# A change to a kernel

A Trainium2 kernel in raw Bass. Each change is traced through the code before it is run; then its result is given, and at the end why.

## The inputs

From the reference program:

~~~python
kernel_name = 'mk_xattn_ffn_d4_seqx_r4_09db22'
~~~

The reference program's inputs, by name, type and shape:

~~~text
x: float32 [4, 512, 256]
ctx_1024: float32 [4, 64, 256]
L0_xattn_Wq: float32 [256, 256]
L0_xattn_bq: float32 [256]
L0_xattn_Wkv: float32 [256, 512]
L0_xattn_bkv: float32 [512]
L0_xattn_Wo: float32 [256, 256]
L0_xattn_bo: float32 [256]
L0_ffn_router_w: float32 [256, 8]
L0_ffn_gate_proj: float32 [8, 256, 704]
L0_ffn_up_proj: float32 [8, 256, 704]
L0_ffn_down_proj: float32 [8, 704, 256]
L1_xattn_fm_w: float32 [16, 16]
L1_xattn_fm_b: float32 [16]
L1_xattn_fc_w: float32 [256, 512]
L1_xattn_fc_b: float32 [256]
L1_ffn_w_ln1: float32 [256]
L1_ffn_w_ln2: float32 [256]
L1_ffn_W_kvd: float32 [256, 64]
L1_ffn_W_qd: float32 [256, 64]
L1_ffn_W_ku: float32 [64, 128]
L1_ffn_W_qu: float32 [64, 128]
L1_ffn_W_vu: float32 [64, 256]
L1_ffn_W_ropeq: float32 [64, 128]
L1_ffn_W_ropek: float32 [256, 128]
L1_ffn_W_o: float32 [256, 256]
L1_ffn_Wg_s: float32 [256, 256]
L1_ffn_Wu_s: float32 [256, 256]
L1_ffn_Wd_s: float32 [256, 256]
L1_ffn_Wg_r: float32 [7, 256, 256]
L1_ffn_Wu_r: float32 [7, 256, 256]
L1_ffn_Wd_r: float32 [7, 256, 256]
L1_ffn_W_router: float32 [256, 7]
L1_ffn_routing_bias: float32 [7]
L2_ffn_w_gate: float32 [704, 256]
L2_ffn_w_up: float32 [704, 256]
L2_ffn_w_down: float32 [256, 704]
L3_xattn_w_q: float32 [256, 256]
L3_xattn_b_q: float32 [256]
L3_xattn_w_k: float32 [256, 256]
L3_xattn_b_k: float32 [256]
L3_xattn_w_v: float32 [256, 256]
L3_xattn_b_v: float32 [256]
L3_xattn_w_o: float32 [256, 256]
L3_xattn_b_o: float32 [256]
L3_ffn_Wg: float32 [256, 8]
L3_ffn_W1: float32 [8, 256, 512]
L3_ffn_W2: float32 [8, 256, 512]
L3_ffn_W3: float32 [8, 512, 256]
~~~

## The kernel

This version passes the check below. Parts that the changes do not touch are left out, as marked.

~~~python
from contextlib import ExitStack
import numpy as np
import concourse.bass as bass
from concourse import mybir
ALU = mybir.AluOpType
ACT = mybir.ActivationFunctionType
F32 = mybir.dt.float32
BF16 = mybir.dt.bfloat16
I32 = mybir.dt.int32
U32 = mybir.dt.uint32
AX_X = mybir.AxisListType.X
P = 128
B, S, D = 4, 512, 256
T = B * S // P
TB = S // P
KC = D // P
L = 64
H, HD = 16, 16
HC = H // KC
SCALE = HD ** -0.5
LAT = 64
HH = HD // 2
NE = 8
TOP = 2
LN_EPS, RMS_EPS, L2_EPS = 1e-5, 1e-5, 1e-12
ROUTED = (TOP * B * S + NE * (P - 1)) // P
SLOTS = ROUTED * P
# ... lines 28 to 30 left out
def _constants():
# ... lines 32 to 54 left out
    inv = np.float32(1.0) / np.float32(10000.0) ** (np.arange(0, HH, 2, dtype=np.float32) / np.float32(HH))
# ... lines 56 to 67 left out
class Semaphores:
# ... lines 69 to 75 left out
    def __call__(self, name):
        self.made.append(self.nc.alloc_semaphore(f"{self.tag}_{name}"))
        return self.made[-1]
def bcast(ap, axis, n):
    ap = ap.unsqueeze(axis)
    shape = list(ap.shape)
    shape[axis] = n
    return ap.broadcast_to(shape)
# ... lines 84 to 87 left out
def build(nc, ctx, ins, out):
    def sb(name, shape, dt=F32):
        return ctx.enter_context(nc.sbuf_tensor(name, shape, dt))
    consts = sb("consts", [P, ins["consts"].shape[1]])
    def const(k):
        return consts[:, CONST[k][0]:CONST[k][1]]
    ident, ones = const("ident"), const("ones")
    x = sb("x", [P, T, D])
    inner = sb("inner", [P, T, D])
    xn = sb("xn", [P, T, D])
    xnT = sb("xnT", [P, KC, T * P])
    ctx_tok = sb("ctx_tok", [L, B, D])
# ... lines 100 to 105 stand in the diff
    x_rows = nc.dram_tensor("x_rows", [B * S, D], F32, kind="Internal").ap()
    y_slots = nc.dram_tensor("y_slots", [SLOTS, D], F32, kind="Internal").ap()
    RING = 16
    pool_sem = lambda n: ctx.enter_context(nc.semaphore(n))
    weights_loaded = [ctx.enter_context(nc.semaphore(f"weights_loaded{n}")) for n in range(2)]
    rows_in = [pool_sem(f"rows_in{j}") for j in range(2)]
    rows_got = [pool_sem(f"rows_got{r}") for r in range(RING)]
# ... lines 113 to 117 left out
    loads = []
# ... lines 119 to 152 left out
    w.fc1, w.bo1 = matrix("L1_xattn_fc_wT", 2 * D, D), spread("L1_xattn_fc_b", D)
    w.ln1, w.ln2 = spread("L1_ffn_w_ln1", D), spread("L1_ffn_w_ln2", D)
    w.kvd, w.qd = matrix("L1_ffn_W_kvd", D, LAT), matrix("L1_ffn_W_qd", D, LAT)
# ... lines 156 to 164 left out
    w.fm = sb("fm_diag", [P, P])
    w.fmb = sb("fm_bias", [P, 1])
    w.fm_signs = sb("fm_signs", [P, 2, P])
    w.fmb_signs = sb("fm_bias_signs", [P, 1])
    w.fmb_row = sb("fm_bias_row", [P, HD])
    with ExitStack() as st:
        sem = Semaphores(nc, st, "p")
        loaded, made, tr_done, tr_copied, prep = (sem(n) for n in (
            "loaded", "made", "tr", "trc", "prep"))
        fm_rows = st.enter_context(nc.sbuf_tensor("fm_rows", [P, HD], F32))
        tp = st.enter_context(nc.psum_tensor("ctx_tp", [P, KC, B * L], F32))
        ctx_load = st.enter_context(nc.sbuf_tensor("ctx_load", [P, B * L // P, D], F32))
        with nc.Block() as block:
            FIRST = 7
            @block.sync
            def _(sp):
# ... lines 181 to 185 left out
                sp.dma_start(w.fmb_row[:], ins["L1_xattn_fm_b"].partition_broadcast(P)).then_inc(loaded, 16)
                sp.dma_start(fm_rows[:], ins["L1_xattn_fm_wT"]).then_inc(loaded, 16)
                sp.dma_start(w.fmb[:], ins["L1_xattn_fm_b8"]).then_inc(loaded, 16)
                for dst, src in loads[0:first_loads]:
                    sp.dma_start(dst, src).then_inc(weights_loaded[0], 16)
            @block.vector
            def _(dve):
# ... lines 193 to 198 stand in the diff
                nc.vector.tensor_copy(ones_h[:], ones).then_inc(prep, 1)
                dve.wait_ge(made, 1)
                for half, sign in ((slice(0, P // 2), 1.0), (slice(P // 2, P), -1.0)):
                    for u in range(2):
                        nc.vector.tensor_scalar(w.fm_signs[:, u, half], w.fm[:, u * P // 2:(u + 1) * P // 2], sign, None, ALU.mult)
                    nc.vector.tensor_scalar(w.fmb_signs[half, :], w.fmb[half, :], sign, None, ALU.mult).then_inc(prep, 1)
                dve.wait_ge(tr_done, 1)
                nc.vector.tensor_copy(ctxT[:].rearrange("p k b l -> p k (b l)"), tp[:]).then_inc(prep, 1)
                for k in range(KC):
                    nc.vector.tensor_copy(ctxT2[:, k], bcast(tp[:, k, :].rearrange("p (b l) -> p b l", b=B), 2, 2))\
                        .then_inc(prep, 1)
            @block.tensor
            def _(pe):
                pe.wait_ge(loaded, 16 * FIRST)
                for t in range(B * L // P):
                    for k in range(KC):
                        last = nc.tensor.transpose(tp[:, k, t * P:(t + 1) * P], ctx_load[:, t, k * P:(k + 1) * P], ident)
                last.then_inc(tr_done, 1)
    def stay_busy(to, count):
        columns = to.shape[-1] // P
        for _ in range(count):
            nc.tensor.matmul(to.rearrange("p (a c) -> p a c", c=P), ident_h[:], bcast(ones_h[:], 1, columns), start=True, stop=True)
    def normalise(tag, x, xn, rms_weight=None, router=None, stats=None, stats_of_xn=None, arriving=None, early=()):
        with ExitStack() as st:
            sem = Semaphores(nc, st, tag)
            tmp = lambda n, s: st.enter_context(nc.sbuf_tensor(f"{tag}_{n}", s, F32))
            stats_done, step, rooted, xn_ready, turned, copied = (sem(n) for n in (
                "stats", "step", "root", "xn", "turned", "copied"))
            st6 = tmp("st6", [P, T, 6]) if stats is None else stats
            mean, var, dif = tmp("mean", [P, T]), tmp("var", [P, T]), tmp("dif", [P, T])
            m2, root, rstd = tmp("m2", [P, T]), tmp("root", [P, T]), tmp("rstd", [P, T])
            tp = [st.enter_context(nc.psum_tensor(f"{tag}_tp{j}", [P, KC, P], F32)) for j in range(4)]
            idle = st.enter_context(nc.psum_tensor(f"{tag}_idle", [P, S], F32))
# ... lines 232 to 236 left out
            with nc.Block() as block:
                if arriving is not None or early:
                    @block.sync
                    def _(sp):
                        if arriving is not None:
                            sp.wait_ge(*arriving)
                        for dst, source, loaded in early:
                            sp.dma_start(dst, source).then_inc(loaded, 16)
# ... lines 245 to 290 left out
                def _(act):
                    act.preload_act_table(ACT.Sqrt)
                    act.wait_ge(step, 8 if rms_weight is None else 9)
                    nc.scalar.activation(root[:], var[:], ACT.Sqrt).then_inc(rooted, 1)
                    for t in range(T if stats_of_xn is None else 0):
                        act.wait_ge(turned, t + 1)
                        nc.scalar.copy(xnT[:, :, t * P:(t + 1) * P], tp[t % 4][:]).then_inc(copied, 1)
                @block.tensor
                def _(pe):
# ... lines 300 to 313 left out
                    for t in range(T if stats_of_xn is None else 0):
                        if t >= 4:
                            pe.wait_ge(copied, t - 3)
                        pe.wait_ge(xn_ready, t + 1)
                        for k in range(KC):
                            last = nc.tensor.transpose(tp[t % 4][:, k, :], xn[:, t, k * P:(k + 1) * P], ident)
                        last.then_inc(turned, 1)
                        if router is None:
                            stay_busy(idle[:, 0:2 * P], 1)
                        if router is not None and t % TB == 1 and t > TB:
                            logits(t // TB - 1)
                    if router is not None:
# ... lines 326 to 333 stand in the diff
        QC, HQ = KC * SG, HC // SG
# ... lines 335 to 457 stand in the diff
                        last.then_inc(sc_made, 1)
                    def turn_outputs(t, j):
                        pe.wait_ge(o_done, t + 1)
                        for c in range(OC):
                            last = nc.tensor.transpose(ob[j][:, c * P:(c + 1) * P],
                                                       ho[:].rearrange("p h d -> p (h d)")[:, c * P:(c + 1) * P], ident)
                        last.then_inc(ot_made, 1)
# ... lines 465 to 471 left out
                    def project(t):
                        pe.wait_ge(ot_done, t + 1)
                        if positive(t):
                            pe.wait_ge(added, t)
                        for c in range(OC):
                            last = nc.tensor.matmul(yb[:], hoT[:, c, :], wo[:, c, :], start=(c == 0), stop=(c == OC - 1))
                        last.then_inc(y_made, 1)
# ... lines 479 to 509 left out
                        body(i)
                    body(PAIR - 1, last_pair=True)
                    turn_outputs(T - 1, 1)
                    project(T - 1)
                @block.scalar
# ... lines 515 to 526 stand in the diff
                    def copy_outputs(t, j):
                        act.wait_ge(ot_made, t + 1)
                        nc.scalar.copy(hoT[:].rearrange("p c q -> p (c q)"), ob[j][:]).then_inc(ot_done, 1)
                    def copy_probs(t, j):
                        for half in range(2):
                            act.wait_ge(pt_made, t * 2 + half + 1)
                            nc.scalar.copy(pT[:, 4 * half:4 * half + 4, :].rearrange("p r q -> p (r q)"), sc[j][:, half, :])\
# ... lines 534 to 557 left out
                def _(dve):
                    def less_maximum(t, j):
# ... lines 560 to 563 left out
                        nc.vector.tensor_tensor(pr[j][:], s3, bcast(mx[:], 2, L), ALU.subtract).then_inc(less_done, 1)
                    def sums(t, j):
# ... lines 566 to 568 left out
                        nc.vector.reciprocal(rs[j][:], sm[:]).then_inc(rec_done, 1)
                    def divide(t, j):
                        dve.wait_ge(rec_done, t + 1)
                        dve.wait_ge(o_made, t + 1)
                        nc.vector.tensor_tensor(ho[:], ob[j][:].rearrange("p (h d) -> p h d", d=VD),
# ... lines 574 to 579 stand in the diff
                        nc.vector.bn_stats(st6[:, t, :], x[:, t, :])
                    def body(i, first=False, last_pair=False):
                        t = i * 2
                        if not first:
                            divide(t - 1, 1)
                            statistics(t - 2)
# ... lines 586 to 605 left out
    def cross_attention_turned(tag, wq, wk, wv, wo, bq, bk, bv, bo, loads=()):
# ... lines 607 to 609 left out
        U = UT * P
        UNITS = T // UT
        PER_B = S // U
        PAIRS = H // 2
        assert R == 2 * HD and P == 2 * L
        with ExitStack() as st:
            sem = Semaphores(nc, st, tag)
            tmp = lambda n, s: st.enter_context(nc.sbuf_tensor(f"{tag}_{n}", s, F32))
            ps = lambda n, s: st.enter_context(nc.psum_tensor(f"{tag}_{n}", s, F32))
            kd = tmp("kd", [P, B, KC, 2, L])
            vd = tmp("vd", [P, B, PAIRS, 2, HD])
# ... lines 621 to 624 left out
            qb, ob, rb = (ps(n, [P, KC, U]) for n in ("qb", "ob", "rb"))
            sum_to, spread_to = (const(n).rearrange("p (v c) -> p v c", c=2 * HD) for n in ("sumto", "spread"))
            yb = ps("yb", [P, UT, D])
            prep = st.enter_context(ExitStack())
            tmp_p = lambda n, s: prep.enter_context(nc.sbuf_tensor(f"{tag}_{n}", s, F32))
            kT, vt = tmp_p("kT", [P, KC, B, L]), tmp_p("vt", [P, B, H, HD])
            k_made, k_done, v_made, v_done = (sem(n) for n in ("kmade", "kdone", "vmade", "vdone"))
# ... lines 632 to 646 left out
                def _(pool):
                    nc.gpsimd.memset(nm_parts[:], 0.0)
                    nc.gpsimd.tensor_copy(pick[:].rearrange("p g (a l) -> p (g a) l", l=L), bcast(const("pick"), 2, L))
                    nc.gpsimd.tensor_tensor(x[:], x[:], bcast(bo[:], 1, T), ALU.add)
# ... lines 651 to 669 left out
            qT = tmp("qT", [P, 2, KC, U])
# ... lines 671 to 673 left out
            q_made, q_done, s_made, max_done, nm_turned, nm_copied, st_made, exp_done, o_made, o_copied, sums_made, rec_done, \
                rec_spread, o_done, y_made, added, nm_split, nm_step = (sem(n) for n in (
# ... lines 676 to 680 left out
                    def _(sp):
                        for dst, src in loads:
                            sp.dma_start(dst, src).then_inc(weights_loaded[1], 16)
                        sp.wait_ge(weights_loaded[1], 16 * len(loads))
# ... lines 685 to 841 left out
                    def invert(u):
                        dve.wait_ge(sums_made, u + 1)
                        nc.vector.reciprocal(rc[:], rb[:, 0, 0:P]).then_inc(rec_done, 1)
# ... lines 845 to 850 left out
                    def add(u):
                        dve.wait_ge(y_made, u + 1)
                        nc.vector.tensor_tensor(x[:, u * UT:(u + 1) * UT, :], yb[:], x[:, u * UT:(u + 1) * UT, :], ALU.add)\
                            .then_inc(added, 1)
                    def statistics(u):
                        dve.wait_ge(added, u + 1)
                        for t in range(u * UT, (u + 1) * UT):
                            nc.vector.bn_stats(st6[:, t, :], x[:, t, :])
# ... lines 859 to 874 left out
    def latent_attention(tag, x):
# ... lines 876 to 878 left out
        SIDE = 4
        GROUPS = B * H // SIDE
        SLOTS_HELD = 4
        assert len(Q_PARTS) * HD == P
        with ExitStack() as st:
# ... lines 884 to 899 left out
            qr, kr = (weights.enter_context(nc.sbuf_tensor(f"{tag}_{n}", s, F32)) for n, s in (
# ... lines 901 to 903 left out
                def _(dve):
                    half = HH * H // 2
                    for dst, src in ((qr[:], w.ropeq[:]), *((kr[:, k, :], w.ropek[:, k, :]) for k in range(KC))):
                        nc.vector.tensor_scalar(dst[:, 0:half], src[:, half:], -1.0, None, ALU.mult)
                        nc.vector.tensor_copy(dst[:, half:], src[:, 0:half])
            with ExitStack() as s2:
                sem2 = Semaphores(nc, s2, f"{tag}p")
                ps2 = lambda n, s: s2.enter_context(nc.psum_tensor(f"{tag}p_{n}", s, F32))
# ... lines 912 to 965 left out
                    def _(act):
                        with act.Fori(0, B) as b:
                            for n in range(2):
                                act.wait_ge(lat_made, b * 2 + n + 1)
                                nc.scalar.copy(lat[n][:], lp[n][0:LAT, :]).then_inc(lat_done, 1)
                            act.wait_ge(v_made, b + 1)
                            nc.scalar.copy(va[:, bass.ts(b, TB), :, :].rearrange("p t h d -> p t (h d)"), vp[:])\
                                .then_inc(v_done, 1)
# ... lines 974 to 1015 left out
                    def _(pool):
                        with pool.Fori(0, B) as b:
                            for n, (both, done) in enumerate(((sin_k, k_done), (sin_q, q_done))):
                                pool.wait_ge(both, b + 2)
                                pool.wait_ge(split_done[n], b * 2 + 1)
                                nc.gpsimd.tensor_tensor(whole[n], t1[n], t2[n], ALU.add).then_inc(done, 1)
# ... lines 1022 to 1042 left out
            TILE = P // SIDE
# ... lines 1044 to 1050 left out
            with ExitStack() as s2:
                sem2 = Semaphores(nc, s2, f"{tag}a")
                ps2 = lambda n, s: s2.enter_context(nc.psum_tensor(f"{tag}a_{n}", s, F32))
# ... lines 1054 to 1084 left out
                with nc.Block() as block:
# ... lines 1086 to 1121 left out
                        def invert(o):
                            dve.wait_ge(sums_in, (o + 1) * 16)
                            nc.vector.reciprocal(rc[:], sums[:]).then_inc(rec_done, 1)
# ... lines 1125 to 1129 left out
                        def add(t):
                            dve.wait_ge(out_made, t + 1)
                            nc.vector.tensor_tensor(x[:, t, :], bank[t % 3][:, 0:D], x[:, t, :], ALU.add).then_inc(added, 1)
                            if t:
                                statistics(t - 1)
                        def statistics(t):
                            dve.wait_ge(added, t + 1)
                            nc.vector.bn_stats(st6[:, t, :], x[:, t, :])
# ... lines 1138 to 1230 left out
                    def _(pe):
# ... lines 1232 to 1295 left out
                        def project(t):
                            if t < 3:
                                pe.wait_ge(max_done, HEADS * TB)
                            else:
                                pe.wait_ge(added, t - 2)
                            pe.wait_ge(y_made, (t // TB + 1) * KC)
                            for k in range(KC):
                                last = nc.tensor.matmul(bank[t % 3][:, 0:D], yT[:, k, t * P:(t + 1) * P], w.o1[:, k, :],
                                                        start=(k == 0), stop=(k == KC - 1))
                            last.then_inc(out_made, 1)
                        for k in range(TB):
                            values(GROUPS - 1, k)
# ... lines 1308 to 1314 stand in the diff
        assert NB % 2 == 1
        with ExitStack() as st:
            tmp = lambda n, s, dt=F32: st.enter_context(nc.sbuf_tensor(f"{tag}_{n}", s, dt))
            wt = [tmp(f"wt{k}", [P, T]) for k in range(TOP)]
            slot = [tmp(f"slot{k}", [P, T], U32) for k in range(TOP)]
            owner = tmp("owner", [P, ROUTED], I32)
# ... lines 1321 to 1323 left out
            if shared:
                NB = (TOP * B * S + E * (P - 1)) // P
                with ExitStack() as s2:
                    kept = s2.enter_context(nc.semaphore(f"{tag}_kept"))
# ... lines 1328 to 1332 left out
                    with ExitStack() as s3:
                        beside_route = SharedExpert(s3, f"{tag}s", *shared, F, into, fills, kept)
                        with ExitStack() as s4:
                            lp = s4.enter_context(nc.psum_tensor(f"{tag}_lp", [P, T, NE], F32))
                            normalise(f"{tag}n", x, xn, rms_weight, (lp, wr, E), st6, early=beside_route.weights)
                            route(tag, lp, E, wt, slot, owner, token, bias, x, outer, beside_route)
                    kept_blocks(tag, kept_gu, kept_d, (kept, 16 * len(fills[0] + fills[1])), F, NB, E, owner, token)
            else:
                with ExitStack() as s2:
                    lp = s2.enter_context(nc.psum_tensor(f"{tag}_lp", [P, T, NE], F32))
# ... lines 1343 to 1365 stand in the diff
                            if n >= RING:
                                pool.wait_ge(used, n - RING + 1)
                            pool.indirect_dma_start(got[:, n % RING, :], None, y_slots[0:NB * P, :], bass.IndirectOffsetOnAxis(
                                ap=slot[n % TOP][:, n // TOP:n // TOP + 1], axis=0)).then_inc(rows_got[n % RING], 16)
                    @block.sync
                    def _(sp):
                        if result is not None:
                            tiles = result.rearrange("b (t p) d -> p (b t) d", p=P)
                            STORES = ((0, 4), (4, 8), (8, 12), (12, 14), (14, 15), (15, 16))
                            for lo, hi in STORES:
                                sp.wait_ge(used, hi * TOP)
                                sp.dma_start(tiles[:, lo:hi, :], into[:, lo:hi, :]).then_inc(stored, 16)
                            sp.wait_ge(stored, 16 * len(STORES))
                    @block.vector
                    def _(dve):
                        for n in range(T * TOP):
                            t, k = n // TOP, n % TOP
                            dve.wait_ge(rows_got[n % RING], 16 * (layer * T * TOP // RING + n // RING + 1))
                            if n:
                                dve.wait_ge(used, n)
                            nc.vector.scalar_tensor_tensor(into[:, t, :], got[:, n % RING, :], wt[k][:, t:t + 1], into[:, t, :],
                                                           ALU.mult, ALU.add).then_inc(used, 1)
# ... lines 1388 to 1392 left out
    class SharedExpert:
        def __init__(self, st, tag, w_gate, w_up, w_down, F, into, fills, kept):
            self.FC, self.into, self.fills, self.kept, self.tag = F // P, into, fills, kept, tag
            FC = self.FC
            sem = Semaphores(nc, st, tag)
# ... lines 1398 to 1405 left out
        def banks(self, st):
            ps = lambda n, s: st.enter_context(nc.psum_tensor(f"{self.tag}_{n}", s, F32))
            self.gp, self.up, self.yp = ps("gp", [P, self.FC, S]), ps("up", [P, self.FC, S]), [ps(f"yp{j}", [P, 2, D]) for j in range(2)]
# ... lines 1409 to 1450 left out
        def add(self, dve, b):
            for g in range(2):
                dve.wait_ge(self.y_made, b * 2 + g + 1)
                tiles = slice(b * TB + g * 2, b * TB + g * 2 + 2)
                nc.vector.tensor_tensor(self.into[:, tiles, :], self.yp[g][:], self.into[:, tiles, :], ALU.add).then_inc(self.added, 1)
    def route(tag, lp, E, wt, slot, owner, token, bias, x, outer, beside=None, rows=None):
        NB = ROUTED
        with ExitStack() as st:
            sem = Semaphores(nc, st, f"{tag}r")
            tmp = lambda n, s, dt=F32: st.enter_context(nc.sbuf_tensor(f"{tag}r_{n}", s, dt))
            ps = lambda n, s: st.enter_context(nc.psum_tensor(f"{tag}r_{n}", s, F32))
# ... lines 1462 to 1466 left out
            cnt, over, nb, part, first = tmp("cnt", [P, NE]), tmp("over", [P, NE, T]), tmp("nb", [P, NE]), \
# ... lines 1468 to 1480 left out
            if beside is None:
                idle = ps("idle", [P, S])
# ... lines 1483 to 1667 left out
    def blocks(tag, w_gate, w_up, w_down, F, NB, experts_n, owner, token, rounds=None):
# ... lines 1669 to 1875 left out
                def _(sp):
                    for n in range(NB):
                        sp.wait_ge(y_copied, n + 1)
                        sp.dma_start(y_slots.rearrange("(n p) d -> n p d", p=P)[n], yb[n % 2][:]).then_inc(rows_out[n % 2], 16)
                    sp.wait_ge(rows_out[0], 16 * (before[0] + (NB + 1) // 2))
                    sp.wait_ge(rows_out[1], 16 * (before[1] + NB // 2))
                @block.gpsimd
                def _(pool):
                    for n in range(NB):
                        if n >= 2:
                            pool.wait_ge(x_turned, n - 1)
                        nc.gpsimd.tensor_copy(index[n % 2][:], token[:, n:n + 1]).then_inc(index_ready, 1)
                        pool.wait_ge(index_ready, n + 1)
                        nc.gpsimd.tensor_tensor(spare[:], const("place"), const("place"), ALU.add)
                        pool.indirect_dma_start(xb[n % 2][:], None, x_rows, bass.IndirectOffsetOnAxis(ap=index[n % 2][:], axis=0))\
                            .then_inc(rows_in[n % 2], 16)
# ... lines 1892 to 2001 left out
            idle = ps("idle", [P, S])
# ... lines 2003 to 2041 left out
                    def add(b):
                        for n in range(2):
                            g = b * 2 + n
                            dve.wait_ge(picked, g + 1)
                            nc.vector.tensor_tensor(x[:, g * 2:g * 2 + 2, :], yp[g % 2][:], x[:, g * 2:g * 2 + 2, :],
                                                    ALU.add).then_inc(added, 1)
# ... lines 2048 to 2109 left out
        for dst, src, n, (am, sc, rc, a, mg), result, before in jobs:
# ... lines 2111 to 2114 left out
        for am, sc, rc, a, mg, src, dst, result, before in parts:
            nc.vector.tensor_reduce(am, src, AX_X, ALU.max, apply_absolute_value=True).then_inc(done, 1)
        for j, (am, sc, rc, a, mg, src, dst, result, before) in enumerate(parts):
            after(j, 1)
            nc.vector.tensor_scalar(rc, am, SIXTH_UP, 1e-12, ALU.mult, ALU.max).then_inc(done, 1)
        for am, sc, rc, a, mg, src, dst, result, before in parts:
# ... lines 2121 to 2123 left out
        for j, (am, sc, rc, a, mg, src, dst, result, before) in enumerate(parts):
            after(j, 2)
            nc.vector.reciprocal(rc, rc).then_inc(done, 1)
        for j, (am, sc, rc, a, mg, src, dst, result, before) in enumerate(parts):
            after(j, 4)
            nc.vector.tensor_tensor(v3(a), src, bcast(rc, 2, FP4_BLOCK), ALU.mult).then_inc(done, 1)
        for j, (am, sc, rc, a, mg, src, dst, result, before) in enumerate(parts):
            after(j, 5)
            nc.vector.tensor_scalar(mg.bitcast(U32), a.bitcast(U32), EXPONENT, None, ALU.bitwise_and).then_inc(done, 1)
        for j, (am, sc, rc, a, mg, src, dst, result, before) in enumerate(parts):
            after(j, 6)
            nc.vector.tensor_scalar(mg, mg, 1.0, HALVES_OF_ONE, ALU.max, ALU.mult).then_inc(done, 1)
        for j, (am, sc, rc, a, mg, src, dst, result, before) in enumerate(parts):
            after(j, 7)
            nc.vector.tensor_tensor(a, a, mg, ALU.add).then_inc(done, 1)
        for j, (am, sc, rc, a, mg, src, dst, result, before) in enumerate(parts):
            after(j, 8)
            nc.vector.tensor_tensor(a, a, mg, ALU.subtract).then_inc(done, 1)
        for j, (am, sc, rc, a, mg, src, dst, result, before) in enumerate(parts):
# ... lines 2143 to 2146 left out
        dst, src, n, (am, sc, rc, a, mg), result, before = job
# ... lines 2148 to 2200 left out
        def banks(self, st):
            self.tp = [st.enter_context(nc.psum_tensor(f"{self.tag}_tp{k}", [P, 512], F32)) for k in range(2)]
# ... lines 2203 to 2220 left out
        def copy(self, act):
            for n, (m, parts, dst) in enumerate(self.jobs):
                act.wait_ge(self.turned, n + 1)
                nc.scalar.copy(dst, self.tp[n % 2][0:dst.shape[0], 0:dst.shape[1]]).then_inc(self.copied, 1)
    def fp4_feed_forward(tag, F, weights):
# ... lines 2226 to 2228 left out
        with ExitStack() as st:
# ... lines 2230 to 2247 left out
            with nc.Block() as block:
# ... lines 2249 to 2273 left out
                    def add(n):
                        dve.wait_ge(y_made, n + 2)
                        nc.vector.tensor_tensor(x[:, n, :], yp[:], x[:, n, :], ALU.add).then_inc(added, 1)
# ... lines 2277 to 2327 left out
                def _(pe):
# ... lines 2329 to 2361 left out
                    pe.sem_inc(added, 1)
                    pe.sem_inc(y_made, 1)
# ... lines 2364 to 2377 left out
                    turn_hidden(T - 1)
                    down(T - 2)
                    down(T - 1)
    fp4_weights = Fp4Weights("f2w", 704)
    stages = [
        lambda: (normalise("n0", x, xn, arriving=(weights_loaded[0], 16 * first_loads)),
# ... lines 2384 to 2391 stand in the diff
                         bias=w.rbias, outer=x),
        lambda: (normalise("n5", x, xn, stats=st6), nearest_context("c2")),
        lambda: (normalise("n6", x, xn), fp4_feed_forward("f2", 704, fp4_weights)),
        lambda: (normalise("n7", x, xn), cross_attention_turned("a3", w.q3, w.k3, w.v3, w.o3, w.bq3, w.bk3, w.bv3, w.bo3)),
        lambda: experts("e3", 2, x, w.router[2], ins["L3_ffn_W1"], ins["L3_ffn_W2"], ins["L3_ffn_W3"], 512,
                        result=out),
# ... lines 2398 to 2432 left out
~~~

## The check

Each version is built for the chip and then run in the instruction-level simulator with its race detector on. The run must end, and the outputs must be finite and agree with the reference within bounds. A version can fail by a data race, a semaphore race, a deadlock, NaN or inf, wrong values, a read of memory that it has not written, or a refusal by the build. The simulator fills memory that was never written with NaN and refuses most reads of bytes that still belong to an earlier tile. The race detector takes semaphore waits and drains, with what follows from them, as order. Queue order serves between TensorE's matmuls and transposes, except in the row-tile case below; on another engine it does not order a compute instruction's write after an earlier compute instruction's read, whatever the distance. It also counts as data races, when nothing orders them, two engines on one PSUM bank and 32-partition quadrant, reads included; two matmuls from different row tiles of one tiling mode into one bank and quadrant; and two Pool instructions in which different Q7 cores both read or both write the same 16 partitions, the cores being counted from each operand's start partition. A wait on an engine's compute instruction covers its earlier compute instructions. Most reads of SBUF or PSUM bytes last written under another tensor's name are refused, padding included.

## Change 1, to the kernel above

~~~diff
--- before.py
+++ after.py
@@ -100,6 +100,7 @@
     ctxT = sb("ctxT", [P, KC, B, L])
     ctxT2 = sb("ctxT2", [P, KC, B, 2, L])
     st6 = sb("stats", [P, T, 6])
+    eps = sb("eps", [P, 1])
     ident_h = sb("ident_h", [P, P], BF16)
     causal_h = sb("causal_h", [P, P], BF16)
     before_h, ones_h = sb("before_h", [P, P], BF16), sb("ones_h", [P, P], BF16)
@@ -193,6 +194,7 @@
                 dve.wait_ge(loaded, 16 * FIRST)
                 nc.vector.tensor_tensor(w.fm[:].rearrange("p (h d) -> p h d", d=HD), bcast(fm_rows[:], 1, HC),
                                         bcast(const("head8"), 2, HD), ALU.mult).then_inc(made, 1)
+                nc.vector.memset(eps[:], LN_EPS)
                 nc.vector.tensor_copy(ident_h[:], ident).then_inc(prep, 1)
                 nc.vector.tensor_copy(causal_h[:], const("causal")).then_inc(prep, 1)
                 nc.vector.tensor_copy(before_h[:], const("before")).then_inc(prep, 1)
@@ -326,8 +328,8 @@
                         logits(B - 1)
                         for b in range(B):
                             turn_logits(b)
-    def cross_attention(tag, wq, wk, wv, wo, bq, bk, bv, bo, features=False, loads=()):
-        SG = 2 if features else 1
+    def feature_attention(tag, layer, wt, slot, NB, fp4, wo, bo):
+        SG = 2
         VD = HD * SG
         OC = H * VD // P
         PAIRS = H // 2
@@ -335,123 +337,159 @@
         with ExitStack() as st:
             sem = Semaphores(nc, st, tag)
             tmp = lambda n, s: st.enter_context(nc.sbuf_tensor(f"{tag}_{n}", s, F32))
-            ps = lambda n, s: st.enter_context(nc.psum_tensor(f"{tag}_{n}", s, F32))
             kd = tmp("kd", [P, B, QC, HQ, L])
             vd = tmp("vd", [P, B, PAIRS, 2, VD])
+            prep = st.enter_context(ExitStack())
+            tmp_p = lambda n, s: prep.enter_context(nc.sbuf_tensor(f"{tag}_{n}", s, F32))
+            ps_p = lambda n, s: prep.enter_context(nc.psum_tensor(f"{tag}_{n}", s, F32))
+            kT, vt, vz = tmp_p("kT", [P, QC, B, L]), tmp_p("vt", [P, B, H, VD]), tmp_p("vz", [P, B, D])
+            moments, root, rstd = tmp_p("moments", [P, T, 2]), tmp_p("root", [P, T]), tmp_p("rstd", [P, T])
+            got = inner
+            fp4.banks(prep)
+            kp, vp = [ps_p(f"kp{c}", [P, 2, B * L]) for c in range(2)], [ps_p(f"vp{c}", [P, 2, D]) for c in range(2)]
+            tp = [ps_p(f"tp{j}", [P, KC, P]) for j in range(2)]
+            used, counted, aggregated, rooted, inverted, xn_ready, turned, copied = (sem(n) for n in (
+                "used", "cnt", "agg", "root", "inv", "xn", "turned", "copied"))
+            k_made, k_done, k_scaled, v_made, v_done, v_exp = (sem(n) for n in (
+                "kmade", "kdone", "kscaled", "vmade", "vdone", "vexp"))
+            with nc.Block() as block:
+                @block.gpsimd
+                def _(pool):
+                    for n in range(T * TOP):
+                        if n >= RING:
+                            pool.wait_ge(used, n - RING + 1)
+                        pool.indirect_dma_start(got[:, n % RING, :], None, y_slots[0:NB * P, :], bass.IndirectOffsetOnAxis(
+                            ap=slot[n % TOP][:, n // TOP:n // TOP + 1], axis=0)).then_inc(rows_got[n % RING], 16)
+                @block.tensor
+                def _(pe):
+                    for g in range(QC):
+                        last = nc.tensor.matmul(kp[g // 2][:, g % 2, :], w.fm_signs[:, g % 2, :],
+                                                ctxT[:, g // 2].rearrange("p b l -> p (b l)"), start=True, stop=True)
+                    last.then_inc(k_made, 1)
+                    for b in range(B):
+                        for k in range(KC):
+                            last = nc.tensor.matmul(vp[b // 2][:, b % 2, k * P:(k + 1) * P], ctxT2[:, k, b].rearrange("p a l -> p (a l)"),
+                                                    w.fm[:], start=True, stop=True)
+                        last.then_inc(v_made, 1)
+                    fp4.turn(pe)
+                    pe.wait_ge(k_done, KC)
+                    for t in range(T):
+                        if t % TB == 0:
+                            if t == T - TB:
+                                pe.wait_ge(used, T * TOP - 2)
+                            stay_busy(kp[0][:].rearrange("p a c -> p (a c)"), 16)
+                        pe.wait_ge(xn_ready, t + 1)
+                        if t >= 2:
+                            pe.wait_ge(copied, t - 1)
+                        for k in range(KC):
+                            last = nc.tensor.transpose(tp[t % 2][:, k, :], xn[:, t, k * P:(k + 1) * P], ident)
+                        last.then_inc(turned, 1)
+                @block.scalar
+                def _(act):
+                    act.preload_act_table(ACT.Exp)
+                    act.wait_ge(k_made, 1)
+                    for c in range(KC):
+                        nc.scalar.activation(kT[:, 2 * c:2 * c + 2].rearrange("p g b l -> p (g b l)"),
+                                             kp[c][:].rearrange("p a c -> p (a c)"), ACT.Exp,
+                                             bias=w.fmb_signs[:, 0:1]).then_inc(k_done, 1)
+                    for b in range(B):
+                        act.wait_ge(v_done, b + 1)
+                        for s in range(SG):
+                            nc.scalar.activation(vt[:, b, :, s * HD:(s + 1) * HD],
+                                                 vz[:, b, :].rearrange("p (h d) -> p h d", d=HD), ACT.Exp,
+                                                 scale=(1.0, -1.0)[s]).then_inc(v_exp, 1)
+                    act.preload_act_table(ACT.Sqrt)
+                    fp4.copy(act)
+                    for b in range(B):
+                        act.wait_ge(aggregated, (b + 1) * TB)
+                        nc.scalar.activation(root[:, b * TB:(b + 1) * TB], moments[:, b * TB:(b + 1) * TB, 1], ACT.Sqrt,
+                                             bias=eps[:, 0:1]).then_inc(rooted, 1)
+                        for t in range(b * TB, (b + 1) * TB):
+                            act.wait_ge(turned, t + 1)
+                            nc.scalar.copy(xnT[:, :, t * P:(t + 1) * P], tp[t % 2][:]).then_inc(copied, 1)
+                @block.vector
+                def _(dve):
+                    def add(t):
+                        for n in range(t * TOP, (t + 1) * TOP):
+                            dve.wait_ge(rows_got[n % RING], 16 * (layer * T * TOP // RING + n // RING + 1))
+                            if n:
+                                dve.wait_ge(used, n)
+                            nc.vector.scalar_tensor_tensor(x[:, t, :], got[:, n % RING, :], wt[n % TOP][:, t:t + 1], x[:, t, :],
+                                                           ALU.mult, ALU.add).then_inc(used, 1)
+                    def statistics(t):
+                        dve.wait_ge(used, (t + 1) * TOP)
+                        nc.vector.bn_stats(st6[:, t, :], x[:, t, :]).then_inc(counted, 1)
+                    def aggregate(t):
+                        dve.wait_ge(counted, t + 1)
+                        nc.vector.bn_aggr(moments[:, t, :], st6[:, t, :]).then_inc(aggregated, 1)
+                    def invert(b):
+                        dve.wait_ge(rooted, b + 1)
+                        nc.vector.reciprocal(rstd[:, b * TB:(b + 1) * TB], root[:, b * TB:(b + 1) * TB]).then_inc(inverted, 1)
+                    def apply(t):
+                        dve.wait_ge(inverted, t // TB + 1)
+                        nc.vector.tensor_scalar(xn[:, t, :], x[:, t, :], moments[:, t, 0:1], rstd[:, t:t + 1],
+                                                ALU.subtract, ALU.mult).then_inc(xn_ready, 1)
+                    def key(b, g):
+                        nc.vector.tensor_tensor(kd[:, b, g], bcast(kT[:, g, b, :], 1, HQ), bcast(const("head4"), 2, L), ALU.mult)
+                    def value(b):
+                        dve.wait_ge(v_exp, SG * (b + 1))
+                        nc.vector.tensor_tensor(vd[:, b], vt[:, b].rearrange("p (r a) d -> p r a d", a=2),
+                                                bcast(bcast(const("parity"), 1, PAIRS), 3, VD), ALU.mult)
+                    for b in range(B):
+                        dve.wait_ge(v_made, b + 1)
+                        nc.vector.tensor_tensor(vz[:, b, :].rearrange("p (h d) -> p h d", d=HD),
+                                                vp[b // 2][:, b % 2, :].rearrange("p (h d) -> p h d", d=HD),
+                                                bcast(w.fmb_row[:], 1, H), ALU.add).then_inc(v_done, 1)
+                    dve.wait_ge(k_done, KC)
+                    nc.vector.tensor_scalar(kT[:].rearrange("p g b l -> p (g b l)"), kT[:].rearrange("p g b l -> p (g b l)"),
+                                            D ** -0.5, None, ALU.mult).then_inc(k_scaled, 1)
+                    dve.wait_ge(k_scaled, 1)
+                    for t in range(T):
+                        add(t)
+                        if t >= 1:
+                            statistics(t - 1)
+                        if t >= 2:
+                            aggregate(t - 2)
+                        key(t // QC, t % QC)
+                        if 4 <= t < 4 + B:
+                            value(t - 4)
+                        if t % TB == 2 and t > TB:
+                            invert(t // TB - 1)
+                            for j in range(TB):
+                                apply((t // TB - 1) * TB + j)
+                    statistics(T - 1)
+                    aggregate(T - 2)
+                    aggregate(T - 1)
+                    invert(B - 1)
+                    for t in range(T - TB, T):
+                        apply(t)
+            prep.close()
+            ps = lambda n, s: st.enter_context(nc.psum_tensor(f"{tag}_{n}", s, F32))
             sc = [ps(f"sc{j}", [P, KC, HC * L]) for j in range(2)]
             ob = [ps(f"ob{j}", [P, H * VD]) for j in range(2)]
             qb, yb = ps("qb", [P, 4, P]), ps("yb", [P, D])
-            prep = st.enter_context(ExitStack())
-            tmp_p = lambda n, s: prep.enter_context(nc.sbuf_tensor(f"{tag}_{n}", s, F32))
-            kT, vt, vz = tmp_p("kT", [P, QC, B, L]), tmp_p("vt", [P, B, H, VD]), tmp_p("vz", [P, B, D])
-            k_made, k_done, k_spread, v_made, v_done, v_exp, v_spread = (sem(n) for n in (
-                "kmade", "kdone", "kspread", "vmade", "vdone", "vexp", "vspread"))
-            with nc.Block() as block:
-                @block.tensor
-                def _(pe):
-                    for g in range(QC):
-                        if features:
-                            last = nc.tensor.matmul(ob[g // 2][:, g % 2 * B * L:(g % 2 + 1) * B * L], w.fm_signs[:, g % 2, :],
-                                                    ctxT[:, g // 2].rearrange("p b l -> p (b l)"), start=True, stop=True)
-                        else:
-                            for k in range(KC):
-                                last = nc.tensor.matmul(qb[:, 2 * g:2 * g + 2, :], wk[:, k, g * P:(g + 1) * P],
-                                                        ctxT[:, k].rearrange("p b l -> p (b l)"),
-                                                        start=(k == 0), stop=(k == KC - 1))
-                    last.then_inc(k_made, 1)
-                    for b in range(B):
-                        for k in range(KC):
-                            lhs = ctxT2[:, k, b].rearrange("p a l -> p (a l)")
-                            dst = sc[b // 2][:, b % 2, 0:D]
-                            if features:
-                                last = nc.tensor.matmul(dst[:, k * P:(k + 1) * P], lhs, w.fm[:], start=True, stop=True)
-                            else:
-                                last = nc.tensor.matmul(dst, lhs, wv[:, k, :], start=(k == 0), stop=(k == KC - 1))
-                        last.then_inc(v_made, 1)
-                @block.scalar
-                def _(act):
-                    if features:
-                        act.wait_ge(k_made, 1)
-                        for c in range(KC):
-                            nc.scalar.activation(kT[:, 2 * c:2 * c + 2].rearrange("p g b l -> p (g b l)"), ob[c][:], ACT.Exp,
-                                                 bias=w.fmb_signs[:, 0:1]).then_inc(k_done, 1)
-                        for b in range(B):
-                            act.wait_ge(v_done, b + 1)
-                            for s in range(SG):
-                                nc.scalar.activation(vt[:, b, :, s * HD:(s + 1) * HD],
-                                                     vz[:, b, :].rearrange("p (h d) -> p h d", d=HD), ACT.Exp,
-                                                     scale=(1.0, -1.0)[s]).then_inc(v_exp, 1)
-                @block.gpsimd
-                def _(pool):
-                    nc.gpsimd.tensor_tensor(x[:], x[:], bcast(bo[:], 1, T), ALU.add)
-                @block.vector
-                def _(dve):
-                    if not features:
-                        dve.wait_ge(k_made, 1)
-                        for c in range(KC):
-                            nc.vector.tensor_scalar(kT[:, c].rearrange("p b l -> p (b l)"),
-                                                    qb[:, 2 * c:2 * c + 2, :].rearrange("p a t -> p (a t)"),
-                                                    bk[:, c:c + 1], SCALE, ALU.add, ALU.mult).then_inc(k_done, 1)
-                    for b in range(B):
-                        dve.wait_ge(v_made, b + 1)
-                        src = sc[b // 2][:, b % 2, 0:D]
-                        if features:
-                            nc.vector.tensor_tensor(vz[:, b, :].rearrange("p (h d) -> p h d", d=HD),
-                                                    src.rearrange("p (h d) -> p h d", d=HD),
-                                                    bcast(w.fmb_row[:], 1, H), ALU.add).then_inc(v_done, 1)
-                        else:
-                            nc.vector.tensor_tensor(vt[:, b].rearrange("p h d -> p (h d)"), src, bv[:],
-                                                    ALU.add).then_inc(v_done, 1)
-                    dve.wait_ge(k_done, KC)
-                    for b in range(B):
-                        for g in range(QC):
-                            key = bcast(kT[:, g, b, :], 1, HQ)
-                            mask = bcast(const("head4" if features else "head8"), 2, L)
-                            nc.vector.tensor_tensor(kd[:, b, g], key, mask, ALU.mult).then_inc(k_spread, 1)
-                    if features:
-                        dve.wait_ge(k_spread, B * QC)
-                        nc.vector.tensor_scalar(kd[:].rearrange("p b g h l -> p (b g h l)"),
-                                                kd[:].rearrange("p b g h l -> p (b g h l)"), D ** -0.5, None,
-                                                ALU.mult).then_inc(k_spread, 1)
-                        dve.wait_ge(v_exp, SG * B)
-                    else:
-                        dve.wait_ge(v_done, B)
-                    for b in range(B):
-                        nc.vector.tensor_tensor(vd[:, b], vt[:, b].rearrange("p (r a) d -> p r a d", a=2),
-                                                bcast(bcast(const("parity"), 1, PAIRS), 3, VD), ALU.mult)\
-                            .then_inc(v_spread, 1)
-            prep.close()
             qT = tmp("qT", [P, 2, QC, P])
             pr = [tmp(f"pr{j}", [P, H, L]) for j in range(2)]
             pT, ho, hoT = tmp("pT", [P, PAIRS, P]), tmp("ho", [P, H, VD]), tmp("hoT", [P, OC, P])
             mx, sm = tmp("mx", [P, H]), tmp("sm", [P, H])
             rs = [tmp(f"rs{j}", [P, H]) for j in range(2)]
             q_made, q_done, sc_made, max_done, less_done, exp_done, sum_done, rec_done, pt_made, pt_half, o_made, \
-                o_done, ot_made, ot_done, y_made, added = (sem(n) for n in (
-                    "q", "qd", "sc", "max", "less", "exp", "sum", "rec", "pt", "ptd", "o", "od", "ot", "otd", "y", "added"))
+                o_done, ot_made, ot_done, y_made, added, biased = (sem(n) for n in (
+                    "q", "qd", "sc", "max", "less", "exp", "sum", "rec", "pt", "ptd", "o", "od", "ot", "otd", "y", "added", "biased"))
             PAIR = T // 2
-            Q_OPS = 1 if features else KC
             with nc.Block() as block:
-                if loads:
-                    @block.sync
-                    def _(sp):
-                        for dst, src in loads:
-                            sp.dma_start(dst, src).then_inc(weights_loaded[1], 16)
-                        sp.wait_ge(weights_loaded[1], 16 * len(loads))
+                @block.gpsimd
+                def _(pool):
+                    nc.gpsimd.tensor_tensor(x[:], x[:], bcast(bo[:], 1, T), ALU.add).then_inc(biased, 1)
                 @block.tensor
                 def _(pe):
                     def queries(t):
                         for g in range(QC):
-                            if features:
-                                last = nc.tensor.matmul(qb[:, g, :], w.fm_signs[:, g % 2, :], xnT[:, g // 2, bass.ts(t, P)],
-                                                        start=True, stop=True)
-                            else:
-                                for k in range(KC):
-                                    last = nc.tensor.matmul(qb[:, g, :], wq[:, k, g * P:(g + 1) * P],
-                                                            xnT[:, k, bass.ts(t, P)], start=(k == 0), stop=(k == KC - 1))
+                            last = nc.tensor.matmul(qb[:, g, :], w.fm_signs[:, g % 2, :], xnT[:, g // 2, bass.ts(t, P)],
+                                                    start=True, stop=True)
                         last.then_inc(q_made, 1)
                     def scores(t, j, b):
-                        pe.wait_ge(q_done, (t + 1) * Q_OPS)
+                        pe.wait_ge(q_done, t + 1)
                         for g in range(QC):
                             last = nc.tensor.matmul(sc[j][:, g // SG, g % SG * HQ * L:(g % SG + 1) * HQ * L], qT[:, j, g, :],
                                                     kd[:, b, g].rearrange("p h l -> p (h l)"), start=True, stop=True)
@@ -515,12 +553,7 @@
                 def _(act):
                     def queries(t, j):
                         act.wait_ge(q_made, t + 1)
-                        if features:
-                            nc.scalar.activation(qT[:, j], qb[:], ACT.Exp, bias=w.fmb_signs[:, 0:1]).then_inc(q_done, 1)
-                        else:
-                            for c in range(KC):
-                                nc.scalar.activation(qT[:, j, c, :], qb[:, c, :], ACT.Identity, bias=bq[:, c:c + 1])\
-                                    .then_inc(q_done, 1)
+                        nc.scalar.activation(qT[:, j], qb[:], ACT.Exp, bias=w.fmb_signs[:, 0:1]).then_inc(q_done, 1)
                     def exponentials(t, j):
                         act.wait_ge(less_done, t + 1)
                         nc.scalar.activation(pr[j][:], pr[j][:], ACT.Exp).then_inc(exp_done, 1)
@@ -574,6 +607,7 @@
                                                 bcast(rs[j][:], 2, VD), ALU.mult).then_inc(o_done, 1)
                     def add(t):
                         dve.wait_ge(y_made, t + 1)
+                        dve.wait_ge(biased, 1)
                         nc.vector.tensor_tensor(x[:, t, :], yb[:], x[:, t, :], ALU.add).then_inc(added, 1)
                     def statistics(t):
                         dve.wait_ge(added, t + 1)
@@ -1308,7 +1342,7 @@
                         for t in range(T):
                             project(t)
     def experts(tag, layer, x, wr, w_gate, w_up, w_down, F, rms_weight=None, shared=None, bias=None, outer=None,
-                beside=None, result=None):
+                beside=None, result=None, follow=None):
         E = NE - 1 if shared else NE
         NB = ROUTED
         into = x if outer is None else outer
@@ -1343,23 +1377,14 @@
                     normalise(f"{tag}n", x, xn, rms_weight, (lp, wr, E), st6)
                     route(tag, lp, E, wt, slot, owner, token, bias, x, outer, rows=beside)
                 blocks(tag, w_gate, w_up, w_down, F, NB, E, owner, token, beside)
+            if follow is not None:
+                follow(wt, slot, NB)
+                return
             with ExitStack() as s2:
                 sem = Semaphores(nc, s2, tag)
                 got = s2.enter_context(nc.sbuf_tensor(f"{tag}_got", [P, RING, D], F32))
                 used, stored = sem("used"), sem("stored")
-                if beside is not None:
-                    beside.banks(s2)
-                    idle = s2.enter_context(nc.psum_tensor(f"{tag}_idle", [P, S], F32))
                 with nc.Block() as block:
-                    if beside is not None:
-                        @block.tensor
-                        def _(pe):
-                            beside.turn(pe)
-                            pe.wait_ge(used, T * TOP - 4)
-                            stay_busy(idle[:], 24)
-                        @block.scalar
-                        def _(act):
-                            beside.copy(act)
                     @block.gpsimd
                     def _(pool):
                         for n in range(T * TOP):
@@ -2384,8 +2409,8 @@
                  cross_attention_turned("a0", w.q0, w.kv0[:, :, 0:D], w.kv0[:, :, D:2 * D], w.o0, w.bq0, w.bk0, w.bv0, w.bo0,
                                  loads=loads[first_loads:])),
         lambda: experts("e0", 0, x, w.router[0], ins["L0_ffn_gate_proj"], ins["L0_ffn_up_proj"], ins["L0_ffn_down_proj"], 704,
-                        beside=fp4_weights),
-        lambda: (normalise("n2", x, xn, stats=st6), cross_attention("a1", None, None, None, w.fc1, None, None, None, w.bo1, features=True)),
+                        beside=fp4_weights,
+                        follow=lambda wt, slot, NB: feature_attention("a1", 0, wt, slot, NB, fp4_weights, w.fc1, w.bo1)),
         lambda: (normalise("n3", x, inner, stats=st6, stats_of_xn=st6), normalise("r3", inner, xn, w.ln1[:], stats=st6), latent_attention("l1", inner)),
         lambda: experts("e1", 1, inner, w.router[1], *(ins[f"L1_ffn_W{m}_r"] for m in "gud"), 256, w.ln2[:],
                          shared=[ins[f"L1_ffn_W{m}_s"] for m in "gud"],
~~~

### Trace

1. Hunks in order.
 - `eps` [P,1] in SBUF, at build level.
 - A DVE memset of `eps` in the first block.
 - `cross_attention(features)` becomes `feature_attention`. Its first block now gathers expert rows (`got = inner`), adds them to `x`, computes layer-norm statistics, transposes into `xnT` and runs `fp4.turn`/`fp4.copy`. PSUM there is `fp4.tp`, `kp`, `vp`, `tp`, all in `prep`. `sc`, `ob`, `qb`, `yb` are allocated after `prep.close()`.
 - The second block's Pool bias add gets `biased`, and the query code is specialised.
 - DVE `add` waits on `biased`.
 - `experts` takes `follow` and returns after it. The beside code leaves its last block.
 - The stage list merges e0, n2 and a1.

2. `eps`. `nc.vector.memset(eps[:], LN_EPS)` has no increment of its own. The reader, the ACT Sqrt with `bias=eps[:, 0:1]`, is many blocks later, where an fp32 [P,1] pointer is a legal bias. Bytes are written under this name before the read. No fault.

3. PSUM space. Does the first block fit eight banks? `fp4.banks` makes two [P,512] tensors: 2 banks. `kp` is two of 2*256*4 = 2048 B: 2 banks. `vp` is two of 2*256*4 = 2048 B: 2 banks. `tp` is two of 1 KiB, at most 2 banks. The total is 8 at most. After the close, `sc` takes 2*4 KiB = 4 banks, `ob` 2, `qb` 1, `yb` 1: 8. The `lp` of `experts` closed with its own stack. It fits as far as the printed lines show.

4. SBUF. The gather ring moves from a 16 KiB `got` to the existing `inner`, [P,16,256], which matches RING = 16. `owner` (39 ints), `wt` and `slot` stay alive during the attention, with the rest of the `experts` stack.

5. Gather. For n = 0..15 the Pool issues freely; n = 16 waits `used` >= 1, which is the release of slot 0; n = 31 waits 16. DVE waits `rows_got[n % RING]` at 16*(0 + n//16 + 1): 16 on the first trip, 32 on the second. That is the removed block's count with layer 0. In add(0), n = 1 waits `used` >= 1 before the second accumulation into `x[:, 0, :]`. No fault.

6. Statistics and deadlock. At t = 6 DVE has run `aggregate(4)`, so `aggregated` = 5. `invert(0)` waits `rooted` >= 1, which needs only 4. At t = 10 `invert(1)` needs ACT past the copies of t = 0..3, whose `xn` was applied at t = 6. At t = 14 `invert(2)` needs `aggregated` >= 12 (13 reached) and the copies of 4..7, applied at t = 10. PE at t = 12 waits `used` >= 30, reached by add(14). The final `invert(3)` needs 16 aggregates and the copies of 8..11, applied at t = 14. PE waits `copied` >= t-1 before reusing `tp[t % 2]`. No cycle appears.

7. K path. PE writes `kp[g // 2][:, g % 2, :]` for g = 0..3, then one `k_made`. ACT reads only after all four, giving `k_done` 2. `stay_busy` on `kp[0]` follows `pe.wait_ge(k_done, KC)`. DVE scales `kT` after `k_done` 2, and `key` runs after `k_scaled`. Ordered.

8. V path. Does PE write a bank while DVE reads it? PE runs, for each b, two matmuls into `vp[b // 2][:, b % 2, k * P:(k + 1) * P]`, then `last.then_inc(v_made, 1)`, with no wait between values of b. DVE runs `dve.wait_ge(v_made, b + 1)` and reads `vp[b // 2][:, b % 2, :]`.
 - b = 0: PE fills `vp[0]` bytes 0..1023, and `v_made` = 1. DVE may read those bytes.
 - b = 1: PE goes straight on to `vp[0]` bytes 1024..2047. Nothing has made it wait for `v_done`.
 - b = 2 and 3 repeat this in `vp[1]`.

9. Are the two halves in different banks? `vp[0]` is 2048 B, and the Trainium skill on PSUM gives a bank as 2 KiB per partition, so an aligned `vp[0]` is exactly one bank. If the tensor started at half a bank, b = 1 and b = 2 would meet in one bank instead, should the two tensors be adjacent. The removed code used `sc[b // 2][:, b % 2, 0:D]` with `sc` of [P, 2, 512]; there b % 2 stepped 2 KiB, a new bank for each b. The new, compact shape loses that.

10. Does another wait order them? DVE's wait for b = 0 is only `v_made` >= 1, and its `k_done` wait comes after the loop. On PE, the `k_done` wait comes after all four b and `fp4.turn`. So the DVE read for b = 0 and the PE writes for b = 1 are unordered on one bank over all four quadrants. The same skill page says different addresses in the same bank and quadrant still collide, and the check counts this as a data race.

11. Remaining places. The bias add on Pool in the second block is ordered before DVE's `x` by `dve.wait_ge(biased, 1)`; `xn` was taken from `x` before the bias. `value(b)` waits `v_exp` >= 2(b+1), matching two exponentials per b. ACT reads `moments` only after `aggregated` counts each tile of its group. The bodies of `fp4.turn` and the left-out attention lines cannot be traced.

12. Weighing. Space, counts and the wait graph close on what is printed. The fault is the V bank: nothing orders PE's b = 1 write against DVE's b = 0 read, so it holds whatever the timing, and it comes at the start of the new block. The forecast is a data race through a PSUM bank conflict on `vp`.

Verdict before the run: it fails with a data race (chance of passing: 6 in 100).

### Result

The version failed with a data race.

~~~text
PsumBankConflict: PSUM bank conflict (core 0): DVE READ(a1_vp0) and the earlier PE WRITE(a1_vp0) both use PSUM bank 4, partitions 0-31, and nothing orders them: the earlier instruction is PE instruction #2133 and engine DVE is only synchronized with PE instructions through #2131.
Prior Instruction I-2941 :  PE Matmult out=[dt.float32@a1_vp0_set+384:[[512, 128], [1, 128]]] in=[dt.float32@fm_diag_set:[[128, 128], [1, 128]], dt.float32@ctxT2_set+640:[[1024, 128], [1, 128]]] start_tensor_calc=True stop_tensor_calc=True tile_size=(128, 128) tile_position=(0, 0)  update:S[a1_vmade]++1
Current Instruction I-3207 : DVE TensorTensor wait:S[a1_vmade]>=1 out=[dt.float32@a1_vz_set:[[1024, 128], [1, 256]]] in=[dt.float32@a1_vp0_set:[[512, 128], [1, 256]], dt.float32@fm_bias_row_set:[[16, 128], [0, 16], [1, 16]]] op=AluOpType.add  update:S[a1_vdone]++1
~~~

## Trying a fix

Steps 8 and 10 found it: DVE I-3207 waits `v_made` >= 1, so it is ordered only through PE #2131. PE #2133 writes `a1_vp0` +384 (b = 1, k = 1), also in bank 4. DVE must wait for both values of each bank, 2 then 4.

~~~diff
--- before.py
+++ after.py
@@ -437,5 +437,5 @@
                                                 bcast(bcast(const("parity"), 1, PAIRS), 3, VD), ALU.mult)
                     for b in range(B):
-                        dve.wait_ge(v_made, b + 1)
+                        dve.wait_ge(v_made, 2 * (b // 2 + 1))
                         nc.vector.tensor_tensor(vz[:, b, :].rearrange("p (h d) -> p h d", d=HD),
                                                 vp[b // 2][:, b % 2, :].rearrange("p (h d) -> p h d", d=HD),
~~~

DVE reads `vp[0]` after `v_made` reaches 2 and `vp[1]` after 4, the last writes to each bank. PE issues all four increments without waiting for DVE, so no cycle arises and no space is added. The remaining risk is a later fault that the first one hid, in the merged normalisation or around the unprinted `fp4.turn`; the printed counts close, so passing is likely. Chance of passing: 82 in 100.

The patched version passed the check.

The pass confirms the waits of 2, 2, 4, 4, and no later fault shows; the patched version was not run on a chip. It cures the fault and gives up the overlap of DVE's even-b read with PE's odd-b writes to that bank. "DVE must wait for both values" is too strong: PE could wait for `v_done` before the odd b instead.

## Why change 1 failed

The deciding rule is the check's: two engines on one bank and quadrant conflict when nothing orders them, whatever the address. In the earlier kernel `sc[b // 2][:, b % 2, 0:D]` stepped 512 fp32, giving each b its own bank, and that protected the same wait.

On a chip (not run) an overlap raises `PSUM_COLLISION` and spoils the data, by the skill page, so the order is missing there too.

The trace in hindsight. Steps 8 to 10 decided it, and they hold. The recount agrees: at most eight banks in each phase, 39 for `ROUTED`, `used` of 30 for PE at t = 12, `aggregated` of 5 at t = 6. Step 9's supposition of a start at half a bank is settled: the message puts the conflicting write and read, one in each half, in bank 4. Steps 3 and 11 rested partly on left-out lines (other allocations, the body of `fp4.turn`). Step 5 calls the gather block of `experts` removed; the block stays in the code, and this stage only returns before it. The trace named no second fault. The patched version changes one printed wait, so its pass supports the closed doubts about space, deadlock and the gather counts, in the simulator only.

To carry over. When a change packs PSUM results that had a bank each into the same quadrants of one bank, recheck each per-result wait: a reader on another engine must wait for the last matmul there, not just for its own half, unless the later matmuls are ordered after the read.
